# A change to a kernel

A Trainium2 kernel in raw Bass. Each change is traced through the code before it is run; then its result is given, and at the end why.

## The inputs

The reference program's inputs, by name, type and shape:

~~~text
x: float32 [2048, 256]
adj: float32 [2048, 2048]
L0_gnn_weight: float32 [256, 256]
L0_gnn_bias: float32 [256]
L0_gnn_node_w: float32 [256, 1]
L0_gnn_edge_w: float32 [256, 256]
L1_gnn_W_sa: float32 [256, 256]
L1_gnn_a_sa: float32 [1, 512]
L1_gnn_W_gcnb: float32 [256, 256]
L1_gnn_b_gcnb: float32 [256]
L1_gnn_Wa: float32 [1, 512]
L1_gnn_ba: float32 [1]
L1_gnn_Wb: float32 [1, 512]
L1_gnn_bb: float32 [1]
L2_gnn_weight: float32 [256, 256]
L3_gnn_W1: float32 [256, 512]
L3_gnn_b1: float32 [512]
L3_gnn_W2: float32 [512, 512]
L3_gnn_b2: float32 [512]
L3_gnn_W3: float32 [512, 256]
L3_gnn_b3: float32 [256]
~~~

## The kernel

This version passes the check below. Parts that the changes do not touch are left out, as marked.

~~~python
from contextlib import ExitStack
import numpy as np
import concourse.bass as bass
from concourse import mybir
F32 = mybir.dt.float32
F32R = mybir.dt.float32r
BF16 = mybir.dt.bfloat16
F16 = mybir.dt.float16
ALU = mybir.AluOpType
ACT = mybir.ActivationFunctionType
AX_X = mybir.AxisListType.X
RMAX = bass.bass_isa.ReduceOp.max
RADD = bass.bass_isa.ReduceOp.add
HI, LO = 0, 1
class Chain:
    def __init__(self, eng, sem):
        self.eng, self.sem, self.base, self.n = eng, sem, 0, 0
    def link(self, ins):
        ins.then_inc(self.sem, 1)
        self.n += 1
        self.eng.wait_ge(self.sem, self.base + self.n)
# ... lines 22 to 34 left out
def build(nc, x_in, adj_in, w0_in, b0_in, node_in, edge_in, wsa_in, asa_in, wg_in, bg_in,
          wa_in, ba_in, wb_in, bb_in, wl2_in, W1_in, b1_in, W2_in, b2_in, W3_in, b3_in, out):
    N, D = x_in.shape
    HID = W1_in.shape[1]
    P = 128
    T = N // P
    KD = D // P
    KH = HID // P
    CB = 512
    B = N // CB
    TB = CB // P
# ... lines 46 to 50 left out
    XS = 2048.0
    TOP = 16384.0
    RE = 6
    DEEP = RE // 2
    AB = 4
    PAIRS = T // 2
    G_BANK = (6, 7, 4, 5)
    AGG_TILES = (4, 3, 3, 2, 2, 2)
    AHEAD = 3
    P0 = [(what, b, f) for what, b in (("turn", 0), ("turn", 1), ("h", 0), ("turn", 2), ("h", 1), ("turn", 3), ("h", 2),
                                       ("h", 3)) for f in range(KD)]
# ... lines 62 to 68 stand in the diff
    def vec_row(v):
        return v.rearrange("(a n) -> a n", a=1).to_broadcast([P, v.shape[0]])
    ctx = ExitStack()
    with ctx:
        def sb(stack, name, shape, dt=F32):
            return stack.enter_context(nc.sbuf_tensor(name, shape, dt))
        def pair(stack, name, shape, dt=F32R):
            return [sb(stack, name + n, shape, dt) for n in ("_hi", "_lo")]
        def sem(name):
            return ctx.enter_context(nc.semaphore(name))
        before = ExitStack()
        sb(before, "first_block", [P, T, CB], BF16)
# ... lines 81 to 83 left out
        adjT = sb(ctx, "adjT", [P, B, T, CB], BF16)
        x = sb(ctx, "x", [P, T, D])
        before = ExitStack()
        adjb = sb(before, "adjb", [P, AB, N], BF16)
        before.close()
        x16 = sb(ctx, "x16", [P, 2, T, D], F16)
# ... lines 90 to 105 left out
        gw = sb(ctx, "gw", [P, 5])
        ex = sb(ctx, "ex", [P, T, 4])
        vj = sb(ctx, "vj", [P, T, 1])
# ... lines 109 to 111 left out
        def in_room(first, *shape):
            flat = room[:, first:first + int(np.prod(shape))]
# ... lines 114 to 118 left out
        w16 = in_room(KD * (2 * D + 6), KD * (D + 4)).bitcast(F16).rearrange("p (a k n) -> p a k n", a=2, k=KD)
# ... lines 120 to 154 left out
        xT16 = sb(pre1, "xT16", [P, KEPT, GROUP], F16)
        pre1.close()
        agg = pair(lay123, "agg", [P, KD, CB])
        lay1 = ExitStack()
        H = pair(lay1, "H", [P, T, D + 2])
        slrow = sb(lay1, "slrow", [P, N])
# ... lines 161 to 163 left out
        nb = sb(main1, "nb", [P, 2, CB], BF16)
        tm = sb(main1, "tm", [P, RE, CB])
        es = pair(main1, "es", [P, RE, CB])
# ... lines 167 to 173 left out
        hf = sb(lay23, "hf", [P, 2, CB])
        hh = pair(lay23, "hh", [P, KH, CB])
# ... lines 176 to 193 left out
        ps = ctx.enter_context(nc.psum_tensor("ps", [P, 8, CB], F32))
        def bank(n, cols=CB):
            return ps[:, n, 0:cols]
        def bank16(n):
            return ps[:, n, :].bitcast(F16)
        def turned16(t, part, k):
            q = (t % 2 * 2 + part) * KD + k
            return xT16[:, t // 2 % KEPT, q * P:(q + 1) * P]
        def adj(b, jt):
            return adjT[:, bass.ds(b, 1), jt, :].rearrange("p a c -> p (a c)")
        def g16(t, part, c0=0, cols=HID):
            return G[:, t, :].bitcast(F16)[:, part * HID + c0:part * HID + c0 + cols]
        f16 = x16[:, :, :, :].rearrange("p a t d -> p (a t d)").rearrange("p (t c) -> p t c", t=T)
        x_landed = [sem(f"x_landed{c}") for c in range(B)]
        we_landed, we_ready = sem("we_landed"), sem("we_ready")
        w0_landed, adj_landed = sem("w0_landed"), [sem(f"adj_landed{k}") for k in range(AB)]
# ... lines 210 to 219 left out
        adjT_landed = [sem(f"adjT_landed{k}") for k in range(AB)]
        fill_ready, exp_done = sem("fill_ready"), sem("exp_done")
        p_hi, p_lo, sup_hi, sup_lo = sem("p_hi"), sem("p_lo"), sem("sup_hi"), sem("sup_lo")
        PT_landed = [sem(f"PT_landed{part}") for part in (HI, LO)]
        pv_mm, pv_read, xb_ready, xb_used = sem("pv_mm"), sem("pv_read"), sem("xb_ready"), sem("xb_used")
        y_normed = sem("y_normed")
        var_ready, rstd_ready = sem("var_ready"), sem("rstd_ready")
        turns = sem("turns")
        act_own, dve_own, pool_own = sem("act_own"), sem("dve_own"), sem("pool_own")
        l1_done, l2_done = sem("l1_done"), sem("l2_done")
        h1_done, h2_done = sem("h1_done"), sem("h2_done")
        conv_hi, conv_lo = sem("conv_hi"), sem("conv_lo")
# ... lines 232 to 237 stand in the diff
        g_mm, g_ev, gate_tanh, gate_ready = sem("g_mm"), sem("g_ev"), sem("gate_tanh"), sem("gate_ready")
        gated_ready, z_ready, sig_ready = sem("gated_ready"), sem("z_ready"), sem("sig_ready")
        dinv_ready, dsc_ready = sem("dinv_ready"), sem("dsc_ready")
        o2_mm, relu_ready, y2_ready = sem("o2_mm"), sem("relu_ready"), sem("y2_ready")
        h_mm, h_f, h_lo = sem("h_mm"), sem("h_f"), sem("h_lo")
# ... lines 243 to 250 left out
        def _(sp):
# ... lines 252 to 267 left out
            def turn_adj(t):
                sp.wait_ge(adj_landed[t % AB], 16 * (t // AB + 1))
# ... lines 270 to 273 left out
                sp.dma_start_transpose(adjT[:, t // TB, :, t % TB * P:(t % TB + 1) * P], adjb[:, t % AB, :]) \
                    .then_inc(adjT_landed[t % AB], 16)
# ... lines 276 to 279 left out
            for t in range(AB):
                turn_adj(t)
            for t in range(T):
                turn_p(t, HI)
                turn_p(t, LO)
                if t + AB < T:
                    turn_adj(t + AB)
            sp.wait_ge(xb_ready, T)
            sp.dma_start(brow[:, :], vec_row(bg_in)).then_inc(bias1_landed, 16)
            sp.wait_ge(H_ready, 2)
# ... lines 290 to 299 left out
            with sp.Fori(0, T // 2) as i:
                for u in range(2):
                    sp.wait_ge(y_normed, 3 * T + 2 * i + u + 1)
# ... lines 303 to 306 left out
        def _(pool):
# ... lines 308 to 324 left out
            def load_adj(t):
                if t >= AB:
                    pool.wait_ge(adjT_landed[t % AB], 16 * (t // AB))
                    pool.wait_ge(fill_ready, t - AB + 1)
                nc.gpsimd.dma_start(adjb[:, t % AB, :], adj_in[t * P:(t + 1) * P, :]).then_inc(adj_landed[t % AB], 16)
# ... lines 330 to 332 left out
            for t in range(AB + 2):
# ... lines 334 to 337 left out
            nc.gpsimd.partition_all_reduce(g1[:, 1:2], g1[:, 0:1], P, RMAX).then_inc(gmax_ready, 1)
            pool.wait_ge(node_exp, 1)
            nc.gpsimd.partition_all_reduce(nst[:, 4:5], nst[:, 3:4], P, RADD).then_inc(node_sum, 1)
            for t in range(AB + 2, 2 * AB):
                load_adj(t)
# ... lines 343 to 352 stand in the diff
                norm_factor(t, t % 2)
                if t + 2 < T:
                    bias_x(t + 2, t % 2)
                if t + 2 * AB < T:
                    load_adj(t + 2 * AB)
# ... lines 358 to 372 stand in the diff
                own.enter(b, TB)
                for k in range(TB):
                    norm_factor(T + b * TB + k, k % 2)
            own.leave(B)
            pool.drain().then_inc(l1_done, 1)
# ... lines 378 to 391 left out
            nc.gpsimd.tensor_tensor(W3s[LO][:, :, :], W3f[:, :, :], W3s[HI][:, :, :].bitcast(F32), ALU.subtract) \
# ... lines 393 to 407 left out
        def _(pe):
            mm = nc.tensor.matmul
            def project(to, s, cols, w, width, tiles=None):
                tiles = tiles or range(KD)
                for k in tiles:
                    for a, b in ((HI, HI), (HI, LO), (LO, HI)):
                        ins = mm(to, s[a][:, k, cols], w[b][:, k, 0:width],
                                 start=(k == 0 and (a, b) == (HI, HI)),
                                 stop=(k == tiles[-1] and a == LO))
                return ins
            pe.wait_ge(const_ready, 3)
            def group0(n):
                if n >= 4:
                    pe.wait_ge(p0_lo, n - 3)
                to = 4 + n % 4
                if n < P0_SUP:
                    what, b, f = P0[n]
                    if what == "turn":
                        pe.wait_ge(x_landed[b], 16)
                        for k in range(TB):
                            ins = nc.tensor.transpose(ps[:, to, k * P:(k + 1) * P],
                                                      x[:, b * TB + k, f * P:(f + 1) * P], ident[:, :])
                    else:
                        pe.wait_ge(we_ready, 1)
                        pe.wait_ge(p0_lo, P0.index(("turn", b, KD - 1)) + 1)
                        for k in range(KD):
                            for p, q in ((HI, HI), (HI, LO), (LO, HI)):
                                ins = mm(bank(to), wes[p][:, k, f * P:(f + 1) * P], xT0[q][:, k, b * CB:(b + 1) * CB],
                                         start=(k == 0 and (p, q) == (HI, HI)), stop=(k == KD - 1 and p == LO))
                else:
                    t = n - P0_SUP
                    pe.wait_ge(w_ready, 1)
                    ins = project(bank(to, D + 2), xT0, slice(t * P, (t + 1) * P), w0s, D + 2)
                ins.then_inc(p0_mm, 1)
            def scores(t):
                if t == 0:
                    pe.wait_ge(p0_lo, P0_SUP)
                for c in range(B):
                    if c % 2 == 0:
                        wait_from(pe, e_read, 2 * (t - 1) + c // 2 + 1)
                    for k in range(KD):
                        for p, q in ((HI, HI), (HI, LO), (LO, HI)):
                            ins = mm(bank(c), hT[p][:, k, t * P:(t + 1) * P], hT[q][:, k, c * CB:(c + 1) * CB],
                                     start=(k == 0 and (p, q) == (HI, HI)), stop=(k == KD - 1 and p == LO))
                    if c % 2:
                        ins.then_inc(e_mm, 1)
            def weighted(t):
                u = t % 2
                wait_from(pe, pv_read, t - 1)
                for part in (HI, LO):
                    pe.wait_ge(PT_landed[part], 16 * (t + 1))
                for jt in range(T):
                    ins = mm(bank(6 + u), PT(HI, u)[:, jt, :], sup[:, jt, :], start=(jt == 0), stop=False,
                             skip_group_check=True)
                    ins = mm(bank(6 + u, D), PT(LO, u)[:, jt, :], sup[:, jt, 0:D], start=False, stop=(jt == T - 1),
                             skip_group_check=True)
                ins.then_inc(pv_mm, 1)
# ... lines 465 to 469 left out
            scores(1)
            pe.wait_ge(p0_lo, P0_GROUPS)
            for t in range(2, T):
                scores(t)
                if t == 2:
# ... lines 475 to 525 stand in the diff
                        wait_from(pe, agg_lo, (layer * B + b) * KD + f - 1)
                    if f == 0 and isinstance(b, int) and b == 0:
                        pe.wait_ge(conv_lo, layer * T + jt + 1)
                    for part in (HI, LO):
                        ins = mm(bank(4 + f), x16[:, part, jt, f * P:(f + 1) * P],
                                 adj(b, jt), start=(jt == 0 and part == HI),
                                 stop=(jt == T - 1 and part == LO))
                    if diag and jt == 0:
                        if isinstance(b, int) and b == 0:
                            pe.wait_ge(conv_lo, layer * T + TB)
                        for k in range(TB):
                            for part in (HI, LO):
                                mm(ps[:, 4 + f, k * P:(k + 1) * P],
                                   tile(x16[:, part, :, f * P:(f + 1) * P], b * TB + k),
                                   identb[:, :], start=False, stop=False, skip_group_check=True)
                    if jt == T - 1:
# ... lines 542 to 547 stand in the diff
                    for k in range(TB):
                        if jt == 0 and b:
                            pe.wait_ge(z_ready, (b - 1) * TB + k + 1)
                        for p, q in ((HI, HI), (HI, LO), (LO, HI)):
                            ins = mm(bank(k, D + 2), es[p][:, (b * T + jt) % RE, k * P:(k + 1) * P], H[q][:, jt, :],
                                     start=(jt == 0 and (p, q) == (HI, HI)), stop=(jt == T - 1 and p == LO))
                ins.then_inc(e_used, 1)
            def neighbours(b):
                pe.wait_ge(agg_lo, (b + 1) * KD)
# ... lines 557 to 582 stand in the diff
            def out2(b):
                pe.wait_ge(w_ready, 3)
                for k in range(TB):
                    if k == 0:
                        pe.wait_ge(agg_lo, (B + b + 1) * KD)
                    pe.wait_ge(relu_ready, TB + (b - 1) * TB + k + 1)
                    project(bank(k, D), agg, slice(k * P, (k + 1) * P), wls, D).then_inc(o2_mm, 1)
            for jt in range(T):
                for f in range(KD):
                    aggregate_tiles(1, 0, f, (jt,), diag=True)
# ... lines 593 to 598 left out
            def hidden1(b):
                pe.wait_ge(agg_lo, (2 * B + b + 1) * KD)
                for o in range(KH):
                    pe.wait_ge(h_f, 2 + b * KH + o - 1)
                    for k in range(KD):
                        for p, q in ((HI, HI), (HI, LO), (LO, HI)):
                            ins = mm(bank(o % 2), W1s[p][:, k, o * P:(o + 1) * P], agg[q][:, k, :],
                                     start=(k == 0 and (p, q) == (HI, HI)), stop=(k == KD - 1 and p == LO))
                    ins.then_inc(h_mm, 1)
            def rows(b, ws, width):
                for k in range(TB):
                    n = b * TB + k
                    pe.wait_ge(r_copied, 2 + n - 1)
                    for o in range(KH):
                        if k == 0:
                            pe.wait_ge(h_lo, 2 + b * KH + o + 1)
                        for p, q in ((HI, HI), (HI, LO), (LO, HI)):
                            ins = mm(bank(2 + k % 2, width), hh[p][:, o, k * P:(k + 1) * P], ws[q][:, o, :],
                                     start=(o == 0 and (p, q) == (HI, HI)), stop=(o == KH - 1 and p == LO))
                    ins.then_inc(r_mm, 1)
            for jt in range(T):
                for f in range(KD):
                    aggregate_tiles(2, 0, f, (jt,))
# ... lines 622 to 630 left out
            def hidden2(b, o):
                pe.wait_ge(h_f, 2 + (B + b - 1) * KH + o + 1)
                for jt in range(T):
                    for part in (HI, LO):
                        ins = mm(bank(4 + o), g16(jt, part, o * P, P), adj(b, jt),
                                 start=(jt == 0 and part == HI), stop=(jt == T - 1 and part == LO))
                ins.then_inc(h_mm, 1)
            for jt in range(T):
                pe.wait_ge(c3_lo, jt + 1)
                for o in range(KH):
                    for part in (HI, LO):
                        ins = mm(bank(4 + o), g16(jt, part, o * P, P), adj(0, jt),
                                 start=(jt == 0 and part == HI), stop=(jt == T - 1 and part == LO))
                    if jt == T - 1:
                        ins.then_inc(h_mm, 1)
# ... lines 646 to 653 left out
            def out3(b, k):
                t, u = TB * b + k, k % 2
                wait_from(pe, o3_read, t - 1)
                for jt in range(T):
                    if isinstance(t, int) and t == 0:
                        pe.wait_ge(c3_lo, T + jt + 1)
                    ins = mm(bank(u), adjT[:, bass.ds(b, 1), jt, k * P:(k + 1) * P].rearrange("p a c -> p (a c)"), f16[:, jt, :], start=(jt == 0),
                             stop=(jt == T - 1))
                ins.then_inc(o3_mm, 1)
# ... lines 663 to 668 left out
        def _(act):
# ... lines 670 to 672 left out
            run = nc.scalar.activation
            def group0(n):
                act.wait_ge(p0_mm, n + 1)
                if n < P0_SUP:
                    what, b, f = P0[n]
                    to = (xT0 if what == "turn" else hT)[HI][:, f, b * CB:(b + 1) * CB]
                    run(to, bank(4 + n % 4), ACT.Copy).then_inc(p0_hi, 1)
                else:
                    run(supf[:, n - P0_SUP, :], bank(4 + n % 4, D), ACT.Copy).then_inc(p0_hi, 1)
            def make_fill(t):
                act.wait_ge(adj_landed[t % AB], 16 * (t // AB + 1))
                if t >= 2:
                    act.wait_ge(e_read, 2 * (t - 1))
                run(fill[:, t % 2, :], adjb[:, t % AB, :], ACT.Copy, scale=BIG, bias=-BIG,
                    accum_out=deg[:, t:t + 1]).then_inc(fill_ready, 1)
            def exp_row(t):
                act.wait_ge(e_maxed, t + 1)
                run(em[:, t % 2, :], em[:, t % 2, :], ACT.Exp, bias=negm[:, t:t + 1], accum_out=Z[:, t:t + 1]) \
                    .then_inc(exp_done, 1)
            def p_high(t):
                wait_from(act, PT_landed[HI], 16 * t)
                act.wait_ge(exp_done, t + 1)
                for h in range(2):
                    cols = slice(h * HALF, (h + 1) * HALF)
                    run(ph[:, cols], em[:, t % 2, cols], ACT.Copy, scale=TOP).then_inc(p_hi, 1)
# ... lines 698 to 706 left out
            make_fill(1)
            for n in range(P0_SUP + 6, P0_GROUPS):
                group0(n)
            act.wait_ge(node_neg, 1)
            run(nl[:, :], nl[:, :], ACT.Exp, bias=nst[:, 2:3], accum_out=nst[:, 3:4]).then_inc(node_exp, 1)
            act.wait_ge(scale_ready, 1)
# ... lines 713 to 718 stand in the diff
            make_fill(3)
            for t in range(2, T):
                exp_row(t)
# ... lines 722 to 750 stand in the diff
            def edge_exp(b, pair):
                n, s = b * PAIRS + pair, slice(2 * (b * PAIRS + pair) % RE, 2 * (b * PAIRS + pair) % RE + 2)
                act.wait_ge(tm_ready, 2 * (n + 1))
                wait_from(act, e_used, n + 1 - DEEP)
                own.link(run(es[HI][:, s, :], tm[:, s, :], ACT.Exp, scale=SLOPE - 1.0))
                run(tm[:, s, :], tm[:, s, :], ACT.Exp, scale=SLOPE - 1.0).then_inc(ef_ready, 1)
            def gates(b):
                act.wait_ge(g_ev, (b + 1) * TB)
                run(gate[:, :, :], gate[:, :, :], ACT.Tanh, scale=0.5).then_inc(gate_tanh, 1)
            def gated(b):
                act.wait_ge(gate_ready, b + 1)
                for k in range(TB):
                    run(g4[:, k, :], g4[:, k, :], ACT.Copy, scale=gate[:, k, 1:2]).then_inc(gated_ready, 1)
            def sigmoid(b, k):
                m = b * TB + k
                act.wait_ge(z_ready, m + 1)
                own.link(run(z[:, k, :], z[:, k, :], ACT.Tanh, scale=0.5))
                act.wait_ge(y_normed, T + m - 1)
                run(y[:, k % 2, :], z[:, k, :], ACT.Copy, scale=0.5, bias=0.5).then_inc(sig_ready, 1)
            def block1(b):
                for pair in range(DEEP, PAIRS):
                    if b and pair - DEEP < TB:
                        sigmoid(b - 1, pair - DEEP)
                    edge_exp(b, pair)
                    if pair == 6:
                        for f in range(KD):
                            agg_high(0, b, f)
                gates(b)
                if b < B - 1:
                    edge_exp(b + 1, 0)
                gated(b)
# ... lines 782 to 791 stand in the diff
            for b in range(B):
                block1(b)
            def conv_high(layer, t, scale):
                if t >= T - TB:
                    act.wait_ge(y_normed, layer * T + t + 1)
                run(x16[:, HI, t, :], x[:, t, :], ACT.Copy, scale=scale).then_inc(conv_hi, 1)
            act.wait_ge(agg_mm, B * KD)
            act.wait_ge(dsc_ready, 1)
            for t in range(T):
                if t >= 4 and t % 2 == 0 and t // 2 - 2 < TB:
                    sigmoid(B - 1, t // 2 - 2)
                conv_high(1, t, dsc[:, t:t + 1])
            act.drain().then_inc(l1_done, 1)
            def relu2(b, tiles=range(TB)):
                for k in tiles:
# ... lines 807 to 809 left out
                    run(xb[:, k % 2, :], bank(k, D), ACT.Relu, scale=dinv[:, bass.ds(n, 1)]).then_inc(relu_ready, 1)
# ... lines 811 to 817 left out
            for k in range(TB):
                relu2(B - 1, (k,))
                for t in range(3 * k, 3 * k + 3):
                    conv_high(2, t, XS)
            for t in range(T - TB, T):
                conv_high(2, t, XS)
            act.wait_ge(wh_landed, 80)
            for f, s in ((W1f[:, :, :], W1s), (W2f, W2s)):
                run(s[HI][:, :, :], f, ACT.Copy).then_inc(wp_hi, 1)
# ... lines 827 to 829 left out
            def hidden(b, o, frm, bias, scale):
                n = b * KH + o
                act.wait_ge(h_mm, n + 1)
                run(hh[HI][:, o, :], bank(frm), ACT.Relu, bias=bias[:, o:o + 1], scale=scale)
                act.wait_ge(h_lo, 2 + n - 1)
                run(hf[:, o % 2, :], bank(frm), ACT.Relu, bias=bias[:, o:o + 1], scale=scale).then_inc(h_f, 1)
            def rows(b, to, first, width):
                for k in range(TB):
                    act.wait_ge(r_mm, b * TB + k + 1)
                    run(tile(to, b * TB + k + first), bank(2 + k % 2, width), ACT.Copy).then_inc(r_copied, 1)
# ... lines 840 to 852 left out
            for t in range(T):
                wait_from(act, c3_lo, t - AHEAD + 1)
                run(g16(t, HI), G[:, t + AHEAD, :], ACT.Copy, scale=g1[:, 2:3]).then_inc(c3_hi, 1)
# ... lines 856 to 865 left out
            for t in range(T):
                run(f16[:, t, 0:D], F[:, t, :], ACT.Copy, scale=g1[:, 2:3]).then_inc(c3_hi, 1)
        @block.vector
        def _(dve):
# ... lines 870 to 872 left out
            tt, stt, ts = nc.vector.tensor_tensor, nc.vector.scalar_tensor_tensor, nc.vector.tensor_scalar
            def split(full, parts):
                own.link(nc.vector.tensor_copy(parts[HI][:, :, :], full))
                own.link(tt(parts[LO][:, :, :], full, parts[HI][:, :, :].bitcast(F32), ALU.subtract))
            def low(to, frm, high):
                return tt(to, frm, high.bitcast(F32), ALU.subtract)
            def normed(m, u, to):
                dve.wait_ge(rstd_ready, m + 1)
                ts(to, y[:, u, :], mv[:, u, 0:1], rstd[:, u, 1:2], ALU.subtract, ALU.mult).then_inc(y_normed, 1)
            def y_free(m):
                dve.wait_ge(y_normed, m - 1)
# ... lines 884 to 889 left out
            low(wes[LO][:, :, :], we[:, :, :], wes[HI][:, :, :]).then_inc(we_ready, 1)
            for n, (what, b, f) in enumerate(P0):
                if n == P0_SUP - 2:
# ... lines 893 to 895 left out
                    low(w0s[LO][:, :, :], w0x[:, :, :], w0s[HI][:, :, :]).then_inc(w_ready, 1)
                dve.wait_ge(p0_hi, n + 1)
                parts, cols = (xT0 if what == "turn" else hT), slice(b * CB, (b + 1) * CB)
                low(parts[LO][:, f, cols], bank(4 + n % 4), parts[HI][:, f, cols]).then_inc(p0_lo, 1)
            def scale_of(n):
                dve.wait_ge(gmax_ready, n)
                own.link(ts(g1[:, 3:4], g1[:, 1:2], 1e-30, 1.0 / TOP, ALU.max, ALU.mult))
                nc.vector.reciprocal(g1[:, 2:3], g1[:, 3:4]).then_inc(scale_ready, 1)
            def masked_max(t, u, h):
                dve.wait_ge(e_mm, 2 * t + h + 1)
                pause(dve, turns)
                banks = ps[:, 2 * h:2 * h + 2, :].rearrange("p a b -> p (a b)")
                cols = slice(h * HALF, (h + 1) * HALF)
                nc.vector.tensor_tensor_reduce(out=em[:, u, cols], in0=banks, in1=fill[:, t % 2, cols], scale=1.0,
                                               scalar=-3.0e38, op0=ALU.add, op1=ALU.max,
                                               accum_out=mx[:, u, h:h + 1]).then_inc(e_read, 1)
            def p_low(t, u):
                wait_from(dve, PT_landed[LO], 16 * t)
                for h in range(2):
                    dve.wait_ge(p_hi, 2 * t + h + 1)
                    cols = slice(h * HALF, (h + 1) * HALF)
                    stt(pl[:, cols], em[:, u, cols], TOP, ph[:, cols], ALU.mult, ALU.subtract).then_inc(p_lo, 1)
            def final0(t, u):
                dve.wait_ge(exp_done, t + 1)
                own.link(ts(rowf[:, u, 0:1], negm[:, t:t + 1], BIG / 2, nl[:, t:t + 1], ALU.is_lt, ALU.mult))
                own.link(nc.vector.reciprocal(rowf[:, u, 1:2], Z[:, t:t + 1]))
                own.link(tt(rowf[:, u, 2:3], rowf[:, u, 0:1], rowf[:, u, 1:2], ALU.mult))
                dve.wait_ge(pv_mm, t + 1)
                dve.wait_ge(xb_ready, t + 1)
                stt(y[:, u, :], bank(6 + u, D), rowf[:, u, 2:3], xb[:, u, :], ALU.mult, ALU.add).then_inc(xb_used, 1)
                dve.wait_ge(xb_used, t + 1)
                stt(y[:, u, :], ps[:, 6 + u, D:2 * D], rowf[:, u, 2:3], y[:, u, :], ALU.mult, ALU.add) \
# ... lines 928 to 936 stand in the diff
            def weight_products():
                dve.wait_ge(wt1_landed, 7 * 16)
                for k in range(KD):
                    for g, c in ((0, D), (1, 0)):
                        own.link(nc.vector.tensor_tensor_reduce(
                            out=scr, in0=wsx[:, k, 0:D], in1=arow[:, c:c + D], scale=1.0, scalar=0.0,
                            op0=ALU.mult, op1=ALU.add, accum_out=wsx[:, k, D + g:D + g + 1]))
                nc.vector.tensor_reduce(gw[:, 0:1], wsx.rearrange("p a b -> p (a b)"), AX_X, ALU.max,
                                        apply_absolute_value=True).then_inc(wsmax_ready, 1)
            def weight_parts():
                dve.wait_ge(wsmax_all, 1)
                own.link(ts(gw[:, 3:4], gw[:, 1:2], 1e-30, 1.0 / TOP, ALU.max, ALU.mult))
                own.link(nc.vector.reciprocal(gw[:, 2:3], gw[:, 3:4]))
                own.link(ts(gw[:, 3:4], gw[:, 3:4], 1.0 / XS, None, ALU.mult))
                own.link(ts(gw[:, 4:5], gw[:, 3:4], -SLOPE, None, ALU.mult))
                own.link(ts(w16[:, HI, :, :], wsx, gw[:, 2:3], None, ALU.mult))
                stt(w16[:, LO, :, :], wsx, gw[:, 2:3], w16[:, HI, :, :], ALU.mult, ALU.subtract) \
# ... lines 954 to 974 stand in the diff
            maxima(0, 0)
            for t in range(T):
                n = P0_SUP + t
                dve.wait_ge(p0_hi, n + 1)
                own.link(nc.vector.tensor_copy(nl[:, t:t + 1], ps[:, 4 + n % 4, D:D + 1]))
                nc.vector.tensor_reduce(smax[:, t:t + 1], bank(4 + n % 4, D), AX_X, ALU.max,
# ... lines 981 to 986 left out
            ts(nst[:, 2:3], nst[:, 1:2], -1.0, None, ALU.mult).then_inc(node_neg, 1)
            scale_of(1)
            maxima(1, 1)
            for c in range(TB):
                part0 = slice(c * T // TB, (c + 1) * T // TB)
                dve.wait_ge(sup_hi, c + 1)
                stt(sup[:, part0, D:2 * D], supf[:, part0, :], g1[:, 2:3], sup[:, part0, 0:D], ALU.mult, ALU.subtract) \
# ... lines 994 to 997 left out
            own.link(ts(nst[:, 3:4], nst[:, 3:4], g1[:, 3:4], 1.0 / TOP, ALU.mult, ALU.mult))
            own.link(ts(nl[:, :], nl[:, :], nst[:, 3:4], None, ALU.mult))
            for t in range(2, T):
                round0(t)
                if t == 4:
# ... lines 1003 to 1030 stand in the diff
                dve.wait_ge(bias1_landed, 48)
                own.link(tt(ex[:, :, 2:4], ex[:, :, 2:4], bab[:, :, :].to_broadcast([P, T, 2]), ALU.add))
                dve.sem_inc(ex_ready, 1)
                dve.wait_ge(dinv_ready, 1)
                ts(dsc[:, :], dinv[:, :], XS, None, ALU.mult).then_inc(dsc_ready, 1)
                dve.wait_ge(w_exp, 1)
                own.link(ts(wi[:, :], wi[:, :], EPS, None, ALU.mult))
            def agg_low(layer, b, f):
                dve.wait_ge(agg_hi, (layer * B + b) * KD + f + 1)
                stt(agg[LO][:, f, :], bank(4 + f), 1.0 / XS, agg[HI][:, f, :].bitcast(F32),
                    ALU.mult, ALU.subtract).then_inc(agg_lo, 1)
            def edge_scores(b, pair):
                j0 = 2 * pair
                own.link(ts(nb[:, :, :], adjT[:, bass.ds(b, 1), j0:j0 + 2, :].rearrange("p a j c -> p (a j) c"), -1.0, -FAR, ALU.add, ALU.mult))
                wait_from(dve, es_lo, b * PAIRS + pair + 1 - DEEP)
                for jt in (j0, j0 + 1):
                    stt(tm[:, (b * T + jt) % RE, :], slrow[:, b * CB:(b + 1) * CB], ex[:, jt, 0:1], nb[:, jt % 2, :],
                        ALU.add, ALU.max).then_inc(tm_ready, 1)
                dve.wait_ge(tm_ready, 2 * (b * PAIRS + pair + 1))
            def edge_low(b, pair):
                n, s = b * PAIRS + pair, slice(2 * (b * PAIRS + pair) % RE, 2 * (b * PAIRS + pair) % RE + 2)
                dve.wait_ge(ef_ready, n + 1)
                wait_from(dve, e_used, n + 1 - DEEP)
                low(es[LO][:, s, :], tm[:, s, :], es[HI][:, s, :]).then_inc(es_lo, 1)
            def neighbours(b):
                for k in range(TB):
# ... lines 1057 to 1059 left out
                    own.link(tt(g4[:, k, :], bank(G_BANK[k], D), brow[:, :], ALU.add))
                    tt(gate[:, k, :], ps[:, G_BANK[k], D:D + 2], tile(ex, n)[:, 2:4], ALU.add).then_inc(g_ev, 1)
            def make_gates(b):
                dve.wait_ge(gate_tanh, b + 1)
                ts(gate[:, :, :], gate[:, :, :], 0.5, 0.5, ALU.mult, ALU.add).then_inc(gate_ready, 1)
            def joined(b):
                dve.wait_ge(e_used, (b + 1) * PAIRS)
                own.link(tt(rz[:, :], ps[:, 0:TB, D:D + 1].rearrange("p a b -> p (a b)"),
# ... lines 1068 to 1070 left out
                own.link(stt(rz[:, :], rz[:, :], gw[:, 3:4], gate[:, :, 0], ALU.mult, ALU.mult))
                for k in range(TB):
                    n = b * TB + k
                    dve.wait_ge(gated_ready, n + 1)
                    stt(z[:, k, :], bank(k, D), rz[:, k:k + 1], g4[:, k, :], ALU.mult, ALU.add) \
# ... lines 1076 to 1086 left out
            def block1(b):
                last = b == B - 1
# ... lines 1089 to 1098 left out
                if not last:
                    edge_scores(b + 1, 0)
                make_gates(b)
                if last:
# ... lines 1103 to 1107 left out
                if not last:
                    edge_scores(b + 1, 1)
                    edge_low(b + 1, 1)
                    edge_scores(b + 1, 2)
            def conv_low(layer, t, scale):
                dve.wait_ge(conv_hi, layer * T + t + 1)
                stt(x16[:, LO, t, :], x[:, t, :], scale, x16[:, HI, t, :], ALU.mult, ALU.subtract) \
# ... lines 1115 to 1123 stand in the diff
            gate_parts()
            dve.wait_ge(sl_read, B)
            for b in range(B):
                block1(b)
            for k in range(TB):
                conv_low(1, 4 + 2 * k, dsc[:, 4 + 2 * k:5 + 2 * k])
# ... lines 1130 to 1137 left out
            low(wls[LO][:, :, :], wlf[:, :, :], wls[HI][:, :, :]).then_inc(w_ready, 1)
            def block2(b, between=lambda k: None):
                for k in range(TB):
# ... lines 1141 to 1148 left out
                    between(k)
# ... lines 1150 to 1159 left out
            block2(B - 1, lambda k: [conv_low(2, t, XS) for t in range(3 * k, 3 * k + 3)])
            for t in range(T - TB, T):
                conv_low(2, t, XS)
            for n, (f, s) in enumerate(((W1f[:, :, :], W1s), (W2f, W2s))):
                dve.wait_ge(wp_hi, n + 1)
                low(s[LO][:, :, :], f, s[HI][:, :, :]).then_inc(wp_ready, 1)
            dve.drain().then_inc(l2_done, 1)
            dve.wait_ge(l2_done, 4)
            def hidden_low(b):
                for o in range(KH):
                    dve.wait_ge(h_f, 2 + b * KH + o + 1)
                    low(hh[LO][:, o, :], hf[:, o % 2, :], hh[HI][:, o, :]).then_inc(h_lo, 1)
            def rows_max(b, of, ahead, first=0):
                for k in range(TB):
                    n = b * TB + k
                    dve.wait_ge(r_copied, 2 + n + 1)
                    nc.vector.tensor_reduce(gm[:, bass.ds(n - first, 1)], tile(of, n - first + ahead), AX_X,
# ... lines 1177 to 1192 left out
            for t in range(T):
                dve.wait_ge(c3_hi, t + 1)
                stt(g16(t, LO), G[:, t + AHEAD, :], g1[:, 2:3], g16(t, HI), ALU.mult, ALU.subtract) \
# ... lines 1196 to 1204 left out
            for t in range(T):
                dve.wait_ge(c3_hi, T + t + 1)
                stt(f16[:, t, D:2 * D], F[:, t, :], g1[:, 2:3], f16[:, t, 0:D], ALU.mult, ALU.subtract) \
                    .then_inc(c3_lo, 1)
            def final3(t, u):
# ... lines 1210 to 1212 left out
                stt(y[:, u, :], bank(u, D), g1[:, 3:4], xb[:, u, :], ALU.mult, ALU.add).then_inc(xb_used, 1)
                dve.wait_ge(xb_used, T + t + 1)
                stt(y[:, u, :], ps[:, u, D:2 * D], g1[:, 3:4], y[:, u, :], ALU.mult, ALU.add).then_inc(o3_read, 1)
# ... lines 1216 to 1250 left out
~~~

## The check

Each version is built for the chip and then run in the instruction-level simulator with its race detector on. The run must end, and the outputs must be finite and agree with the reference within bounds. A version can fail by a data race, a semaphore race, a deadlock, NaN or inf, wrong values, a read of memory that it has not written, or a refusal by the build. The simulator fills memory that was never written with NaN and refuses most reads of bytes that still belong to an earlier tile.

## Change 1, to the kernel above

~~~diff
--- before.py
+++ after.py
@@ -62,7 +62,10 @@
     P0_SUP = len(P0)
     P0_GROUPS = P0_SUP + T
     TURNS, GROUP, KEPT = T // 2, 4 * KD * P, 3
-    AGG_FIRST = (8, 2, 2, 2, 1, 1)
+    CONV_ROUND = {T - 2: (range(0, 3), range(3, 5)), T - 1: (range(5, 8), range(8, 10))}
+    TURN_BANK = (4, 5, 6, 6, 6, 7, 6, 6)
+    AGG_EARLY = 8
+    AGG_FIRST = (2, 2, 1, 1, 1, 1)
     assert HID == CB and N == 2 * 8 * P
     def w_tiles(w):
         return w.rearrange("(k p) n -> p k n", p=P)
@@ -232,6 +235,7 @@
         agg_mm, agg_hi, agg_lo = sem("agg_mm"), sem("agg_hi"), sem("agg_lo")
         wsmax_ready, wsmax_all, w16_ready = sem("wsmax_ready"), sem("wsmax_all"), sem("w16_ready")
         t16_mm, t16_read, sl_mm, sl_read = sem("t16_mm"), sem("t16_read"), sem("sl_mm"), sem("sl_read")
+        ex_made = sem("ex_made")
         p1_mm, p1_hi, p1_lo, ex_ready = sem("p1_mm"), sem("p1_hi"), sem("p1_lo"), sem("ex_ready")
         w_exp, H_ready = sem("w_exp"), sem("H_ready")
         tm_ready, ef_ready, es_lo, e_used = sem("tm_ready"), sem("ef_ready"), sem("es_lo"), sem("e_used")
@@ -343,10 +347,6 @@
             bias_x(0, 0)
             bias_x(1, 1)
             def conv_high(t):
-                if t == 0:
-                    pool.wait_ge(fill_ready, T)
-                    for k in range(AB):
-                        pool.wait_ge(adjT_landed[k], 16 * (T // AB))
                 pool.wait_ge(y_normed, t + 1)
                 nc.gpsimd.tensor_scalar(x16[:, HI, t, :], x[:, t, :], XS, None, ALU.mult).then_inc(conv_hi, 1)
             for t in range(T):
@@ -358,15 +358,8 @@
                 if t == 2:
                     pool.wait_ge(wsmax_ready, 1)
                     nc.gpsimd.partition_all_reduce(gw[:, 1:2], gw[:, 0:1], P, RMAX).then_inc(wsmax_all, 1)
-                if t == T - 5:
-                    for c in range(7):
-                        conv_high(c)
-                if t == T - 4:
-                    for c in range(7, 12):
-                        conv_high(c)
                 if t >= T - 3:
-                    conv_high(t - 1)
-            conv_high(T - 1)
+                    conv_high(t)
             own.link(nc.gpsimd.tensor_scalar(dinv[:, :], deg[:, :], 1.0 / BIG, N + 1.0, ALU.mult, ALU.add))
             nc.gpsimd.tensor_tensor(dinv[:, :], dinv[:, :], mhalf[:, :], ALU.pow).then_inc(dinv_ready, 1)
             with pool.Fori(0, B) as b:
@@ -475,51 +468,48 @@
                     pe.wait_ge(sup_lo, TB)
                 weighted(t - 2)
             def turn16(g):
+                to = TURN_BANK[g]
                 pe.wait_ge(conv_lo, 2 * g + 2)
-                if g >= 2:
-                    pe.wait_ge(t16_read, g - 1)
+                if g == 2:
+                    pe.wait_ge(pv_read, T - 1)
+                if g == 5:
+                    pe.wait_ge(pv_read, T)
+                if to in TURN_BANK[:g]:
+                    pe.wait_ge(t16_read, max(n for n in range(g) if TURN_BANK[n] == to) + 1)
                 for i in range(2):
                     for part in (HI, LO):
                         for k in range(KD):
                             q = (2 * i + part) * KD + k
-                            ins = nc.tensor.transpose(bank16(4 + g % 2)[:, q * P:(q + 1) * P],
+                            ins = nc.tensor.transpose(bank16(to)[:, q * P:(q + 1) * P],
                                                       x16[:, part, 2 * g + i, k * P:(k + 1) * P], identb[:, :])
                 ins.then_inc(t16_mm, 1)
-            def project16(t):
-                if t == 0:
+            def project16(g):
+                if g == 0:
                     pe.wait_ge(w16_ready, 1)
                     pe.wait_ge(e_read, 2 * T)
-                if t >= 4:
-                    pe.wait_ge(p1_hi, t - 3)
-                    pe.wait_ge(p1_lo, t - 3)
-                pe.wait_ge(t16_read, t // 2 + 1)
-                for k in range(KD):
-                    for p, q in ((HI, HI), (HI, LO), (LO, HI)):
-                        ins = mm(bank(t % 4, D + 4), turned16(t, p, k), w16[:, q, k, :],
-                                 start=(k == 0 and (p, q) == (HI, HI)), stop=(k == KD - 1 and p == LO))
+                if g >= 2:
+                    pe.wait_ge(p1_hi, 2 * g - 2)
+                    pe.wait_ge(p1_lo, 2 * g - 2)
+                    pe.wait_ge(ex_made, g - 1)
+                pe.wait_ge(t16_read, g + 1)
+                for t in (2 * g, 2 * g + 1):
+                    for k in range(KD):
+                        for p, q in ((HI, HI), (HI, LO), (LO, HI)):
+                            ins = mm(bank(t % 4, D + 4), turned16(t, p, k), w16[:, q, k, :],
+                                     start=(k == 0 and (p, q) == (HI, HI)), stop=(k == KD - 1 and p == LO))
                 ins.then_inc(p1_mm, 1)
             def left_row(b):
+                pe.wait_ge(ex_made, 2 * b + 2)
                 if b == 0:
-                    pe.wait_ge(p1_lo, T)
-                    pe.wait_ge(pv_read, T)
-                if b >= 2:
-                    pe.wait_ge(sl_read, b - 1)
+                    pe.wait_ge(t16_read, 6)
+                if b == 2:
+                    pe.wait_ge(t16_read, TURNS)
+                if b % 2:
+                    pe.wait_ge(sl_read, (b + 1) // 2)
                 for k in range(TB):
-                    ins = nc.tensor.transpose(ps[:, 6 + b % 2, k * P:(k + 1) * P],
+                    ins = nc.tensor.transpose(ps[:, 6 if b == 2 else 7, k * P:(k + 1) * P],
                                               ex[:, b * TB + k, 1:2].to_broadcast([P, P]), ident[:, :])
                 ins.then_inc(sl_mm, 1)
-            weighted(T - 2)
-            turn16(0)
-            for g in range(1, TURNS):
-                if g == 3:
-                    weighted(T - 1)
-                turn16(g)
-                project16(2 * g - 2)
-                project16(2 * g - 1)
-            project16(T - 2)
-            project16(T - 1)
-            left_row(0)
-            left_row(1)
             def aggregate_tiles(layer, b, f, jts, diag=False):
                 for jt in jts:
                     if jt == 0:
@@ -542,6 +532,28 @@
                         ins.then_inc(agg_mm, 1)
             def aggregate(layer, b, f, diag=False):
                 aggregate_tiles(layer, b, f, range(T), diag)
+            def agg_early(*jts):
+                for jt in jts:
+                    if jt == 0:
+                        pe.wait_ge(t16_read, 2)
+                        for k in range(AB):
+                            pe.wait_ge(adjT_landed[k], 16 * (T // AB))
+                    for f in range(KD):
+                        aggregate_tiles(0, 0, f, (jt,))
+            weighted(T - 2)
+            turn16(0)
+            turn16(1)
+            project16(0)
+            weighted(T - 1)
+            for g in range(1, TURNS - 1):
+                turn16(g + 1)
+                project16(g)
+                agg_early(g - 1)
+                if g == 4:
+                    left_row(0)
+            project16(TURNS - 1)
+            agg_early(TURNS - 2, TURNS - 1)
+            left_row(1)
             def attend(b, pair):
                 pe.wait_ge(es_lo, b * PAIRS + pair + 1)
                 for jt in (2 * pair, 2 * pair + 1):
@@ -557,26 +569,24 @@
                 for k in range(TB):
                     project(bank(G_BANK[k], D + 2), agg, slice(k * P, (k + 1) * P), wgs, D + 2).then_inc(g_mm, 1)
             def block1(b):
-                first, tiles = 0, AGG_TILES if b else AGG_FIRST
+                first, tiles = (0, AGG_TILES) if b else (AGG_EARLY, AGG_FIRST)
                 wait_from(pe, g_ev, b * TB)
                 for pair in range(PAIRS):
                     if pair < len(tiles):
                         for jt in range(first, first + tiles[pair]):
                             for f in range(KD):
                                 aggregate_tiles(0, b, f, (jt,))
-                            if b == 0 and jt == 3:
-                                left_row(2)
-                                left_row(3)
                         first += tiles[pair]
                     if b == 0 and pair == 0:
+                        left_row(2)
+                        left_row(3)
                         pe.wait_ge(H_ready, 2)
+                        pe.wait_ge(p1_lo, T)
                     attend(b, pair)
                     if pair == len(tiles) - 1:
                         if b == 0:
                             pe.wait_ge(sl_read, B)
                         neighbours(b)
-            for k in range(AB):
-                pe.wait_ge(adjT_landed[k], 16 * (T // AB))
             for b in range(B):
                 block1(b)
             pe.drain().then_inc(l1_done, 1)
@@ -713,6 +723,14 @@
             for c in range(TB):
                 part0 = slice(c * T // TB, (c + 1) * T // TB)
                 run(sup[:, part0, 0:D], supf[:, part0, :], ACT.Copy, scale=g1[:, 2:3]).then_inc(sup_hi, 1)
+            def conv_high(tiles):
+                for t in tiles:
+                    if t == 0:
+                        act.wait_ge(fill_ready, T)
+                        for k in (0, 1):
+                            act.wait_ge(adjT_landed[k], 16 * (T // AB))
+                    act.wait_ge(y_normed, t + 1)
+                    run(x16[:, HI, t, :], x[:, t, :], ACT.Copy, scale=XS).then_inc(conv_hi, 1)
             make_fill(2)
             exp_row(1)
             p_high(1)
@@ -722,29 +740,29 @@
                 p_high(t)
                 if t + 2 < T:
                     make_fill(t + 2)
+                if t == T - 3:
+                    conv_high(range(7))
+                if t == T - 2:
+                    conv_high(range(7, 11))
+            conv_high(range(11, 13))
             def turned_read(g):
                 act.wait_ge(t16_mm, g + 1)
                 act.wait_ge(e_read, 2 * T)
                 if g >= KEPT:
-                    act.wait_ge(p1_mm, 2 * (g - KEPT) + 2)
-                run(xT16[:, g % KEPT, :], bank16(4 + g % 2), ACT.Copy).then_inc(t16_read, 1)
-            def projected(t):
-                act.wait_ge(p1_mm, t + 1)
-                own.link(run(vj[:, t, :], ps[:, t % 4, D:D + 1], ACT.Exp, scale=gw[:, 4:5]))
-                run(H[HI][:, t, 0:D], bank(t % 4, D), ACT.Copy, scale=vj[:, t, :]).then_inc(p1_hi, 1)
+                    act.wait_ge(p1_mm, g - KEPT + 1)
+                run(xT16[:, g % KEPT, :], bank16(TURN_BANK[g]), ACT.Copy).then_inc(t16_read, 1)
+            def projected(g):
+                act.wait_ge(p1_mm, g + 1)
+                two, at = slice(2 * g, 2 * g + 2), 2 * (g % 2)
+                own.link(run(vj[:, two, :], ps[:, at:at + 2, D:D + 1], ACT.Exp, scale=gw[:, 4:5]))
+                for i in range(2):
+                    t = 2 * g + i
+                    run(H[HI][:, t, 0:D], bank(at + i, D), ACT.Copy, scale=vj[:, t, :]).then_inc(p1_hi, 1)
+            def column(first, last):
+                run(H[HI][:, first:last, D:D + 1], vj[:, first:last, :], ACT.Copy).then_inc(H_ready, 1)
             def left_row(b):
                 act.wait_ge(sl_mm, b + 1)
-                run(slrow[:, b * CB:(b + 1) * CB], bank(6 + b % 2), ACT.Copy).then_inc(sl_read, 1)
-            turned_read(0)
-            for g in range(1, TURNS):
-                turned_read(g)
-                projected(2 * g - 2)
-                projected(2 * g - 1)
-            projected(T - 2)
-            projected(T - 1)
-            run(H[HI][:, :, D:D + 1], vj[:, :, :], ACT.Copy).then_inc(H_ready, 1)
-            left_row(0)
-            left_row(1)
+                run(slrow[:, b * CB:(b + 1) * CB], bank(6 if b == 2 else 7), ACT.Copy).then_inc(sl_read, 1)
             def agg_high(layer, b, f):
                 act.wait_ge(agg_mm, (layer * B + b) * KD + f + 1)
                 run(agg[HI][:, f, :], bank(4 + f), ACT.Copy, scale=1.0 / XS).then_inc(agg_hi, 1)
@@ -782,10 +800,21 @@
                 if b < B - 1:
                     edge_exp(b + 1, 1)
                     edge_exp(b + 1, 2)
+            turned_read(0)
+            turned_read(1)
+            projected(0)
+            for g in range(1, TURNS - 1):
+                turned_read(g + 1)
+                projected(g)
+                if g == 4:
+                    left_row(0)
             edge_exp(0, 0)
+            projected(TURNS - 1)
+            column(0, T)
+            left_row(1)
+            edge_exp(0, 1)
             left_row(2)
             left_row(3)
-            edge_exp(0, 1)
             act.wait_ge(ex_ready, 1)
             run(wi[:, :], ex[:, :, 1], ACT.Exp, scale=SLOPE).then_inc(w_exp, 1)
             edge_exp(0, 2)
@@ -928,9 +957,10 @@
                     .then_inc(pv_read, 1)
                 dve.wait_ge(pv_read, t + 1)
                 moments(u)
-            def maxima(t, u):
+            def maxima(t, u, between=()):
                 dve.wait_ge(fill_ready, t + 1)
                 masked_max(t, u, 0)
+                conv_first(between)
                 masked_max(t, u, 1)
                 dve.wait_ge(e_read, 2 * t + 2)
                 ts(negm[:, t:t + 1], mx[:, u, 0:1], mx[:, u, 1:2], -1.0, ALU.max, ALU.mult).then_inc(e_maxed, 1)
@@ -954,21 +984,27 @@
                     .then_inc(w16_ready, 1)
             def conv_first(tiles):
                 for t in tiles:
+                    if t == 0:
+                        dve.wait_ge(fill_ready, T)
+                        for k in (2, 3):
+                            dve.wait_ge(adjT_landed[k], 16 * (T // AB))
                     dve.wait_ge(conv_hi, t + 1)
                     stt(x16[:, LO, t, :], x[:, t, :], XS, x16[:, HI, t, :], ALU.mult, ALU.subtract) \
                         .then_inc(conv_lo, 1)
-            def projected(t):
-                dve.wait_ge(p1_hi, t + 1)
-                own.link(ts(ex[:, t, :], ps[:, t % 4, D:D + 4], gw[:, 3:4], None, ALU.mult))
-                stt(H[LO][:, t, 0:D], bank(t % 4, D), vj[:, t, :], H[HI][:, t, 0:D].bitcast(F32),
-                    ALU.mult, ALU.subtract).then_inc(p1_lo, 1)
+            def projected(g):
+                two, at = slice(2 * g, 2 * g + 2), 2 * (g % 2)
+                dve.wait_ge(p1_hi, 2 * g + 2)
+                ts(ex[:, two, :], ps[:, at:at + 2, D:D + 4], gw[:, 3:4], None, ALU.mult).then_inc(ex_made, 1)
+                for i in range(2):
+                    t = 2 * g + i
+                    stt(H[LO][:, t, 0:D], bank(at + i, D), vj[:, t, :], H[HI][:, t, 0:D].bitcast(F32),
+                        ALU.mult, ALU.subtract).then_inc(p1_lo, 1)
             def round0(t):
                 u = t % 2
-                maxima(t, u)
+                maxima(t, u, CONV_ROUND.get(t, ((), ()))[0])
                 if t >= 3:
                     final0(t - 3, 1 - u)
-                if t == T - 1:
-                    conv_first(range(3))
+                conv_first(CONV_ROUND.get(t, ((), ()))[1])
                 p_low(t, u)
                 if t >= 3:
                     normed(t - 3, 1 - u, x[:, t - 3, :])
@@ -1003,28 +1039,24 @@
                     weight_products()
                 if t == 6:
                     weight_parts()
-            conv_first(range(3, 10))
+            conv_first(range(10, 12))
             final0(T - 3, 1)
-            conv_first(range(10, 12))
+            conv_first(range(12, 13))
             normed(T - 3, 1, x[:, T - 3, :])
-            conv_first(range(12, 13))
             for part in (HI, LO):
                 own.link(nc.vector.memset(H[part][:, :, D + 1:D + 2].bitcast(F32), 0.0))
             final0(T - 2, 0)
             conv_first(range(13, 14))
+            projected(0)
             normed(T - 2, 0, x[:, T - 2, :])
-            for t in range(4):
-                projected(t)
+            conv_first(range(T - 2, T - 1))
             final0(T - 1, 1)
-            conv_first(range(T - 2, T - 1))
+            projected(1)
             normed(T - 1, 1, x[:, T - 1, :])
-            for t in range(4, 6):
-                projected(t)
+            projected(2)
             conv_first(range(T - 1, T))
-            for t in range(6, T):
-                projected(t)
-            dve.wait_ge(H_ready, 1)
-            low(H[LO][:, :, D:D + 1], vj[:, :, :], H[HI][:, :, D:D + 1]).then_inc(H_ready, 1)
+            for g in range(3, 6):
+                projected(g)
             def gate_parts():
                 split(wgx, wgs)
                 dve.sem_inc(w_ready, 1)
@@ -1115,9 +1147,15 @@
                     .then_inc(conv_lo, 1)
             for k in range(AB):
                 dve.wait_ge(adjT_landed[k], 16 * (T // AB))
+            dve.wait_ge(ex_made, 6)
             dve.wait_ge(sl_read, 1)
             edge_scores(0, 0)
+            projected(TURNS - 2)
             edge_scores(0, 1)
+            projected(TURNS - 1)
+            dve.wait_ge(H_ready, 1)
+            low(H[LO][:, :, D:D + 1], vj[:, :, :], H[HI][:, :, D:D + 1]).then_inc(H_ready, 1)
+            dve.wait_ge(ex_made, TURNS)
             edge_low(0, 0)
             edge_low(0, 1)
             edge_scores(0, 2)
~~~

### Trace

1. Hunks in order.
 - Constants: CONV_ROUND, TURN_BANK, AGG_EARLY=8, smaller AGG_FIRST.
 - New semaphore `ex_made`.
 - Pool: its `conv_high` loses the waits on `fill_ready` and `adjT_landed`, and keeps only tiles 13..15.
 - PE: `turn16` in banks 4 to 7, `project16` by pairs, `left_row` in banks 6 and 7, `agg_early` in banks 4 and 5, new order, `block1` starts at tile 8.
 - ACT: `conv_high` for tiles 0..12, `projected` by pairs, `column`, new order with the edge work.
 - DVE: `conv_first` inside the rounds, `projected` by pairs, new order.

2. Sizes. N = 2048, so T=16, B=4, TB=4, TURNS=8. `G_BANK` and `bank(4 + f)` fit KD=2, D=256. One turn fills 1024 F16 columns, which is one bank. `x16` is 2·16·256·2 = 16 KiB and `adjb` is 4·2048·2 = 16 KiB. The printed open-and-close of `before` puts them on the same bytes. HI covers slots 0 and 1, LO slots 2 and 3.

3. Are the `adjb` bytes free before conversion? ACT waits `fill_ready, T` and slots 0 and 1 at 64 before HI tile 0. DVE waits `fill_ready, T` and slots 2 and 3 at 64 before LO tile 0. Each writer waits for the last transposes out of its own slots. Pool writes HI 13..15 after `y_normed` 14. DVE produced that after seeing `conv_hi`, which ACT incremented after its own waits, so the order carries over.

4. Pool's removed waits also protected `deg`, read by `tensor_scalar(dinv[:, :], deg[:, :], ...)`. Pool now passes `pool.wait_ge(y_normed, 16)` first. DVE made that increment after `fill_ready` 16 in `maxima(15)`, so every accumulator write of `make_fill` precedes the read.

5. In layer 0 `conv_hi` now has two incrementers. Could pool's tile 13 count in place of ACT's tile 12? Pool needs `y_normed` 14, made by `normed(T - 3)`. Just before it DVE runs `conv_first(range(12, 13))`, which waits for `conv_hi` 13. All thirteen ACT increments have therefore arrived before pool's first. Later, `conv_high(14)` needs `y_normed` 15, issued after `conv_first(13)` saw 14. No ambiguous count.

6. Can the conversion in the rounds deadlock? Round 14 waits `conv_hi` 3, then 5. ACT at t=13 runs `make_fill(15)` (needs `e_read` 28, from round 13), then tiles 0..6, needing `y_normed` 7; round 13 leaves 11. `adjT_landed` 64 needs `turn_adj(15)`, after `turn_p(11)` on SP, before round 14's work is needed. Round 15 waits 8, then 10. ACT at t=14 has done tiles 7..10, needing `y_normed` 11. Tiles 11 and 12 need 12 and 13, from rounds 14 and 15. Round 15's `p_low(15)` needs only ACT's `p_high(15)`, which precedes tiles 11 and 12. No cycle. `conv_first` is bound before `maxima(0, 0)` is called.

7. Banks of the turns. g=0 and 1 use 4 and 5; PE has passed `p0_lo, P0_GROUPS`. g=2 uses 6 after `pv_read` 15, so `final0(14)` has read `weighted(14)`. g=3: `t16_read` 3; g=4: 4; g=6: max n is 4, so 5; g=7: 7. g=5 uses 7 after `pv_read` 16. ACT reads the matching `bank16(TURN_BANK[g])`. `xT16` slot reuse at g=3 waits `p1_mm` 1, and `p1_mm` now counts pairs: project16(0) is finished.

8. Projection banks: even g uses 0 and 1, odd g uses 2 and 3. At g=2 PE waits `p1_hi` 2, `p1_lo` 2, `ex_made` 1, which cover every reader of pair 0; at g=7 it waits 12, 12 and 6. DVE waits `p1_hi` 2g+2 before touching either bank, so ACT has left both and ACT and DVE do not collide there. `vj` is ordered by ACT's `own.link`. The shapes [P,2,1] and [P,2,4] match on both sides.

9. Global order. PE: turns 0, 1, project 0, weighted(15), then turn g+1, project g, `agg_early(g-1)`. DVE's d0 (`projected(0)`) sits before normed(14) and needs project 0: `conv_lo` 4, `e_read` 32, `t16_read` 1 are all earlier. weighted(15) needs `pv_read` 14, before d0. turn16(2) needs `pv_read` 15 from `final0(14)`, also before d0. d1 needs project 1, after turn 2; `final0(15)` needs weighted(15), already issued. turn 5 needs `conv_lo` 12 and `pv_read` 16, both before d1. turn 7 needs `conv_lo` 16, after d2; d2 needs project 2, before turn 4. d3 to d5 feed `p1_lo` 12 and `ex_made` 6 for project 7. The chain runs forward.

10. Left rows. b=0: bank 7, `ex_made` 2, `t16_read` 6 (turn 5 read out; issued in the same trip). b=1: bank 7 after `sl_read` 1, `ex_made` 4. b=2: bank 6 after `t16_read` 8. b=3: bank 7 after `sl_read` 2, `ex_made` 8. ACT selects the same banks. LR0 on ACT stands before J5, and PE's left_row(0) before project 5, so neither waits on the other's later work.

11. Edge start. DVE: `ex_made` 6, `sl_read` 1, `edge_scores(0, 0)`, d6, `edge_scores(0, 1)`, d7. ACT: J6, `edge_exp(0, 0)`, J7, column, LR1, `edge_exp(0, 1)`, LR2, LR3. d6 needs J6, before the edge exp; J7 follows `tm_ready` 2, which precedes d6. `edge_low(0, 1)` needs `ef_ready` 2, after LR1, whose transpose follows tiles 6 and 7 on PE. LR2 needs `block1(0)` after tiles 8 and 9; left_row(3) needs `ex_made` 8 from d7. `attend(0, 0)` gets `H_ready` 2, `p1_lo` 16 and, through left_row(3), `ex_made` 8 for banks 0 to 3.

12. Aggregation in banks 4 and 5 starts after `t16_read` 2 and all `adjT_landed` 64, each tile after its `conv_lo`. Tiles 0..7 early and 2+2+1+1+1+1 = 8 later make 16. Other starts meanwhile go to other banks; the Trainium skill's PSUM page limits a `first_mm` clear to its own bank and quadrants, so these sums survive. `neighbours(0)` still comes at pair 5 and waits `sl_read, B`.

13. New overlap: LR0 writes `slrow` while projects 5..7 may still read `xT16`, and DVE writes `nb` and `tm`, and ACT `es`, possibly before project 7 ends. `xT16` belongs to `pre1`, closed before `agg`, H and `slrow` are allocated, so shared bytes are conceivable. No printed line shows an overlap of `xT16` with `slrow`, `nb`, `tm` or `es`. H was already written by `projected` while `xT16` was live.

14. SP's `H_ready` 2 still follows J7 and d7, since `column(0, T)` comes after J7 and the DVE `low` after d7. Loads behind it are no earlier relative to the projections.

15. Weighing: every printed count, bank and order closes. The riskiest visible access is the conversion onto `adjb` bytes together with the shared `conv_hi`, closed by the split `adjT_landed` waits and `conv_first(range(12, 13))` before `normed(T - 3)`. The placement of `xT16` remains the main doubt. The forecast is a pass.

Verdict before the run: it passes the check (chance of passing: 75 in 100).

### Result

The version passed the check. It also gave the right result on a Trainium2 chip.

## Why change 1 passed

A near version failed with a data race:

~~~text
PsumBankConflict: PSUM bank conflict (core 0): DVE READ(ps) and the earlier Activation READ(ps) both use PSUM bank 0, partitions 0-31, and nothing orders them: the earlier instruction is Activation instruction #118 and engine DVE is only synchronized with Activation instructions through #115.
Prior Instruction I-5434 : ACT Activation wait:S[act_own]>=1 out=[dt.float32r@H_hi_set:[[4128, 128], [1, 256]]] in=[dt.float32@ps_set:[[4096, 128], [1, 256]], 0, dt.float32@vj_set:[[16, 128], [1, 1]], 0] func=ActivationFunctionType.Copy  update:S[p1_hi]++1
[cut]
~~~

From that version to this one:

~~~diff
--- before.py
+++ after.py
@@ -359,7 +359,6 @@
                     pool.wait_ge(wsmax_ready, 1)
                     nc.gpsimd.partition_all_reduce(gw[:, 1:2], gw[:, 0:1], P, RMAX).then_inc(wsmax_all, 1)
-                if t >= T - 2:
-                    conv_high(t - 1)
-            conv_high(T - 1)
+                if t >= T - 3:
+                    conv_high(t)
             own.link(nc.gpsimd.tensor_scalar(dinv[:, :], deg[:, :], 1.0 / BIG, N + 1.0, ALU.mult, ALU.add))
             nc.gpsimd.tensor_tensor(dinv[:, :], dinv[:, :], mhalf[:, :], ALU.pow).then_inc(dinv_ready, 1)
@@ -995,9 +994,8 @@
             def projected(g):
                 two, at = slice(2 * g, 2 * g + 2), 2 * (g % 2)
-                dve.wait_ge(p1_mm, g + 1)
+                dve.wait_ge(p1_hi, 2 * g + 2)
                 ts(ex[:, two, :], ps[:, at:at + 2, D:D + 4], gw[:, 3:4], None, ALU.mult).then_inc(ex_made, 1)
                 for i in range(2):
                     t = 2 * g + i
-                    dve.wait_ge(p1_hi, t + 1)
                     stt(H[LO][:, t, 0:D], bank(at + i, D), vj[:, t, :], H[HI][:, t, 0:D].bitcast(F32),
                         ALU.mult, ALU.subtract).then_inc(p1_lo, 1)
~~~

The easiest place to break was DVE's `projected(g)`. Pairing makes one instruction read both banks of a pair: `ts(ex[:, two, :], ps[:, at:at + 2, D:D + 4], ...)`. ACT reads the same two banks for its Exp and two Copies. Before the change each tile had its own bank and DVE waited `p1_hi, t + 1`.

Before that `ts` the near version waited only `p1_mm, g + 1`, which shows that PE is done and says nothing about ACT's reads of the pair. Its message names I-5434, an ACT Copy from bank 0 into H_hi that updates `p1_hi`, and a DVE read of bank 0 that nothing orders after it. The Copy's offsets and `act_own` >= 1 fit g = 0, i = 0. The DVE instruction is not printed, but each `stt` of `projected(0)` waits for its tile's `p1_hi` in the near version too, which leaves that `ts`. The diff's other hunk only moves Pool's conversion of tiles 13 to 15, which touches no PSUM.

The PSUM page states the rule: ScalarE and VectorE may not access one bank and quadrant at once, read against read included. On trn2 that raises `PSUM_COLLISION`.

Here `dve.wait_ge(p1_hi, 2 * g + 2)` is met only when both Copies of the pair have completed. The Exp stands ahead of them behind `own.link`. The next pair uses the other two banks, and PE returns to these at g + 2 only after `p1_hi` and `p1_lo` at 2g + 2 and `ex_made` at g + 1.

The trace in hindsight. Step 8 decided it: "DVE waits `p1_hi` 2g+2 before touching either bank", which is what the near version lacked. Step 15 ranked the conversion onto `adjb` as riskier; its waits hold as steps 3 and 5 say.

One false claim, in step 6: "`p_low(15)` needs only ACT's `p_high(15)`". It also has `wait_from(dve, PT_landed[LO], 16 * t)`, a wait on SP's transposes. That does not wait on tiles 11 and 12, so the conclusion stands.

Step 13 left open where `xT16` and `slrow` lie. The simulator pass shows that no race was reported there.

To carry over. When per-tile PSUM reads on two engines are merged into one read over several banks, check that the wait covers the other engine's last read of every bank in the merged operand, since two reads of one bank collide too.
